# Four-layer graph network on 1354 nodes with top-p attention in layer four

A Trainium2 kernel in raw Bass, and a series of changes to it. Each change is traced through the code, then its result is given.

The kernel works on 11 row tiles of 128 nodes, and each engine runs its own program, much of it per-tile steps through `pipeline`; counting semaphores order the engines against each other. The tensor engine turns, projects, scores and gathers; the scalar engine evaluates exponentials and copies between PSUM and SBUF; the vector engine searches the top-p limits, keeps entries and normalises; `pool` stages queries, and `sp` loads weights and adjacency strips. In layer four the rounds `A0` and `A1` fill `E` with exponentials, find the limit `upper` per row, and keep the entries at or above it, with a branch `unsettled >= 1` for rows whose ties need counting. Beside them a diffusion product runs through `gather_t`, `scale_t`, `turn_t`, `copy_t`, `project_t` and `out_t`, with its first `T_FIRST` = 2 tiles in `A0` and the other 9 in `A1`. Several buffers, such as `L1S`, `ADJ`, `UW` and `UT`, are allocated in a scope that closes at once, so that they share bytes with the buffers allocated after them.

## The inputs

The reference program's inputs, by name, type and shape:

~~~text
x: float32 [1354, 256]
adj: float32 [1354, 1354]
L0_gnn_weight: float32 [256, 256]
L0_gnn_learnable_diag_1: float32 [256]
L0_gnn_bias: float32 [256]
L1_gnn_W_sa: float32 [256, 256]
L1_gnn_a_sa: float32 [1, 512]
L1_gnn_W_gcnb: float32 [256, 256]
L1_gnn_b_gcnb: float32 [256]
L1_gnn_Wa: float32 [1, 512]
L1_gnn_ba: float32 [1]
L1_gnn_Wb: float32 [1, 512]
L1_gnn_bb: float32 [1]
L2_gnn_W_stack: float32 [2, 256, 512]
L3_gnn_W1: float32 [256, 64]
L3_gnn_W2: float32 [64, 64]
L3_gnn_W3: float32 [256, 64]
L3_gnn_U1: float32 [2, 256, 256]
L3_gnn_U2: float32 [2, 256, 256]
L3_gnn_U3: float32 [2, 256, 256]
L3_gnn_gamma: float32 [256]
L3_gnn_beta: float32 [256]
~~~

## The kernel

This version passes the check below. Parts that the changes do not touch are left out, as marked.

~~~python
from contextlib import ExitStack
import concourse.bass as bass
from concourse import mybir
F32 = mybir.dt.float32
F32R = mybir.dt.float32r
U32 = mybir.dt.uint32
ALU = mybir.AluOpType
ACT = mybir.ActivationFunctionType
AX = mybir.AxisListType
P = 128
N = 1354
NT = -(-N // P)
NP = NT * P
D = 256
KB = D // P
BANK = 512
CHUNKS = [(c, min(BANK, N - c)) for c in range(0, N, BANK)]
LN_EPS = 1e-5
SLOPE = 0.01
P_NUC = 0.9
RT = 4
PIECES = [(0, 4), (4, 8), (8, NT)]
BASE_BITS = 0x38000000
TOP_BIT = 26
SEARCH_BITS = 27
COARSE_BITS = {"A0": 5, "A1": 8}
ACT_TILES = 4
T_BANKS = 5
LIFT = 2.0 ** 60
T_FIRST = 2
DVE_TILES = NT - ACT_TILES
PJ = {name: NT * k for k, name in enumerate(["L0", "L1", "L2a", "L2b", "L3q", "L3a"])}
GA = {name: NT * k for k, name in enumerate(["L0", "L1b", "L1a", "L2a", "L2b", "A0", "A1"])}
STR = {name: NT * k for k, name in enumerate(["L2a", "L2b", "A0", "A1"])}
GAL1A = [GA["L1b"] + 2 * t + 2 for t in range(NT)]
GAL1B = [GA["L1b"] + 2 * t + 1 for t in range(NT)]
SCO = {name: NT * k for k, name in enumerate(["L2a", "L2b", "A0", "A1"])}
MSK = {name: NT * k for k, name in enumerate(["L1a", "L2a", "L2b"])}
KEEP = {name: NT * k for k, name in enumerate(["A0", "A1"])}
WPREP = {name: k + 1 for k, name in enumerate(["L0", "L1", "L1r", "L2a", "L2b", "L3q", "L3a"])}
NORM = {name: k + 1 for k, name in enumerate(["L0", "L1", "L2", "L3", "end"])}
def wait(eng, sem, value):
    if isinstance(value, int) and value <= 0:
        return
    eng.wait_ge(sem, value)
def pipeline(eng, *steps, peel=3, first=0, ring=2):
    def turn(t, place, static):
        for lag, step in steps:
            if static and not 0 <= t - lag < NT:
                continue
            step(t - lag, (place - lag) % ring)
    for t in range(first, peel):
        turn(t, t % ring, True)
    if peel < NT:
        assert (NT - peel) % ring == 0
        with eng.Fori(peel, NT - ring + 1, ring) as t:
            for k in range(ring):
                turn(t + k, (peel + k) % ring, False)
    for t in range(NT, NT + max(lag for lag, _ in steps)):
        turn(t, t % ring, True)
# ... lines 61 to 68 left out
def build(nc, x, adjT, w0, d0, b0, w_sa, a_sa, w_gc, b_gc, wa, ba, wb, bb, w_l2, w1, w2, w3, u1, u2, u3, gamma,
          beta, out):
    with ExitStack() as ctx:
        def sb(name, shape, dt=F32, at=ctx):
            return at.enter_context(nc.sbuf_tensor(name, shape, dt))
        def sem(name):
            return ctx.enter_context(nc.semaphore(name))
        X = sb("x_rows", [P, NT, D])
        H = sb("h_rows", [P, NT, D])
        Y = sb("y_rows", [P, NT, D])
# ... lines 79 to 81 left out
        with ExitStack() as whole:
            FG = sb("feat_fb", [P, NT, 2 * D], F32, whole)
        FH = sb("feat_hi", [P, NT, D + 2], F32R)
        FL = sb("feat_lo", [P, NT, D + 2], F32R)
        sb("feat_rest", [P, 16])
        with ExitStack() as whole:
            L1S = sb("e_strip", [P, 2, NP], F32, whole)
            ADJ = sb("adj_strip", [P, 2, NT, P], F32, whole)
        SH = sb("strip_hi_buf", [P, 2, NT, P], F32R)
        SL = sb("strip_lo_buf", [P, 2, NT, P], F32R)
        TMP = sb("tmp", [P, NP])
        with ExitStack() as whole:
            UW = sb("u_weights", [P, KB, 4 * D], F32, whole)
        WH = sb("w_hi_buf", [P, KB, 520], F32R)
        WL = sb("w_lo_buf", [P, KB, 520], F32R)
# ... lines 97 to 101 left out
        stats = sb("stats", [P, NT, 6])
        mv = sb("mean_var", [P, NT, 2])
        var = sb("var_eps", [P, NT])
        std = sb("std", [P, NT])
        rstd = sb("rstd", [P, NT])
        nmr = sb("neg_mean_rstd", [P, NT])
        small = sb("small", [P, 34, NT])
        nmax, zsum, rz, rowsum, rrow, colsum, rcol = (small[:, k, :] for k in range(7))
        cut, mass, bits, cand, keep, zkept, rkept, target = (small[:, 7 + k, :] for k in range(8))
        den, rden, ra = (small[:, 15 + k, :] for k in range(3))
        nudged, relu_sum, sign_sum, upper, below, above, strict, ties, qlim, short, over, acc, open_, tied, bad, lifted = (
            small[:, 18 + k, :] for k in range(16))
        top8 = sb("top8", [P, 2, NT, 8])
        run9 = sb("run9", [P, 2, NT, 9])
        same_tile = sb("same_tile", [P, NT, 9])
        flags = sb("flags", [P, 3])
        real = sb("real_row", [P, 1])
        flag_i = sb("flag_int", [1, 3], U32)
# ... lines 120 to 130 left out
        with ExitStack() as scope:
            AT = sb("adj_t", [P, NT, NP], F32, scope)
            with ExitStack() as s1:
                SLB = sb("s_left", [P, NP], F32, s1)
# ... lines 135 to 141 left out
            with ExitStack() as s2:
                TH = sb("whs_t_hi", [P, 4, NP], F32R, s2)
                TL = sb("whs_t_lo", [P, 4, NP], F32R, s2)
                QH = sb("q_hi", [P, 2, KB, P], F32R, s2)
                QL = sb("q_lo", [P, 2, KB, P], F32R, s2)
                vrow = sb("vrow", [P, D], F32, s2)
        with ExitStack() as scope:
            E = sb("e_rows", [P, NT, N], F32, scope)
            with ExitStack() as s4:
                TQH = sb("qk_t_hi", [P, 2, NP], F32R, s4)
                TQL = sb("qk_t_lo", [P, 2, NP], F32R, s4)
            with ExitStack() as s5:
                EQ = sb("is_tie", [P, NT, N], mybir.dt.uint8, s5)
                UR = sb("u_rows_fb", [P, 2, 2 * D], F32, s5)
            sb("qk_hold", [P, 4 * NP], F32, scope)
            AQH = sb("aq_hi", [P, 2, P], F32R, scope)
            AQL = sb("aq_lo", [P, 2, P], F32R, scope)
            VQH = sb("wqk_hi", [P, KB, D], F32R, scope)
            VQL = sb("wqk_lo", [P, KB, D], F32R, scope)
            with ExitStack() as s6:
                UT = sb("u_turned_fb", [P, 2, 4 * KB, P], F32, s6)
            UA = sb("u_rows_a", [P, NT, D], F32, scope)
            ET2 = sb("kept_tile", [P, NP], F32, scope)
            gam = sb("gamma_bcast", [P, D], F32, scope)
            bet = sb("beta_bcast", [P, D], F32, scope)
        tie_row = [L1S[:, b, 0:N] for b in range(2)]
        kept_t = [TMP[:, :], ET2[:, :]]
        SC = ctx.enter_context(nc.psum_tensor("scores", [P, 3 * BANK], F32))
        TP = ctx.enter_context(nc.psum_tensor("turned_ps", [P, 3 * BANK], F32))
        OUT = [ctx.enter_context(nc.psum_tensor(f"out{b}", [P, BANK], F32)) for b in range(2)]
        pbank = [[SC[:, 0:BANK], SC[:, BANK:2 * BANK], SC[:, 2 * BANK:]],
                 [OUT[0][:, :], OUT[1][:, :], TP[:, 2 * BANK:]]]
        TPS = TP[:, 0:NP].rearrange("p (j i) -> p j i", j=NT)
# ... lines 175 to 199 left out
            "t_gathered", "t_scaled", "t_turned", "t_copied", "t_product", "t_done", "flag_read"))
        cand_ready, act_step = sem("cand_ready"), sem("act_step")
        flag_ready, flag_sum = sem("flag_ready"), sem("flag_sum")
        general = {name: sem(f"general_{name}") for name in KEEP}
        tie_step = {name: sem(f"tie_step_{name}") for name in KEEP}
        second_look = {name: sem(f"second_look_{name}") for name in KEEP}
        limit_ready, row_diff = sem("limit_ready"), sem("row_diff")
        pads = sem("pads")
        col_sums = sem("col_sums")
        dve_done = sem("dve_done")
        fin, x_beta = sem("final_rows"), sem("x_plus_beta")
        dve_mid, dve_tail, dve_seq = (sem(n) for n in ("dve_mid", "dve_tail", "dve_seq"))
        fin_a = sem("final_scaled")
        block = ctx.enter_context(nc.Block())
        def w_rows(w):
            return w.rearrange("(k p) n -> p k n", p=P)
        def jrows(tile):
            return tile[:, 0:NP].rearrange("p (j i) -> p j i", j=NT)
        def turned_bank(b):
# ... lines 219 to 229 left out
        def s_half(t):
            bank = pbank[0][t // 2] if t < 6 else TP[:, (t // 2 - 3) * BANK:(t // 2 - 2) * BANK]
            return bank[:, (t % 2) * D:(t % 2 + 1) * D]
# ... lines 233 to 239 left out
        def _(sp):
# ... lines 241 to 252 left out
            sp.wait_ge(turned, PJ["L0"] + NT)
            sp.dma_start(raw[:, :, 0:D], w_rows(w_gc)).then_inc(ld_w, 16)
            sp.dma_start(raw[:, :, D + 6:D + 6 + D], w_rows(w_sa)).then_inc(ld_w, 16)
            for c, (w, half) in enumerate([(wa, 0), (wb, 0), (wa, 1), (wb, 1)]):
                sp.dma_start(raw[:, :, D + c:D + c + 1],
                             w[0:1, half * D:(half + 1) * D].rearrange("a (k p) -> p k a", p=P),
                             allow_slow_non_contiguous=True).then_inc(ld_w, 16)
            sp.wait_ge(turned, PJ["L1"] + NT)
            sp.dma_start(raw[:, :, 0:64], w_rows(w1)).then_inc(ld_w, 16)
            sp.dma_start(raw[0:64, 0, 64:128], w2).then_inc(ld_w, 16)
            sp.wait_ge(w12_m, 1)
            sp.dma_start(raw[:, :, 0:2 * D], w_rows(w_l2[0])).then_inc(ld_w, 16)
            sp.wait_ge(strip_lo, STR["L2a"] + NT)
            sp.wait_ge(strip_hi, STR["L2a"] + NT)
            sp.dma_start(raw[:, :, 0:2 * D], w_rows(w_l2[1])).then_inc(ld_w, 16)
            sp.wait_ge(strip_lo, STR["L2b"] + NT)
            sp.wait_ge(strip_hi, STR["L2b"] + NT)
            sp.dma_start(raw[:, :, 128:192], w_rows(w3)).then_inc(ld_w, 16)
            sp.wait_ge(gather_read, GA["L2b"] + NT)
            sp.dma_start(gam[:, :], gamma.rearrange("(a n) -> a n", a=1).broadcast_to([P, D])).then_inc(ld_late, 16)
            sp.dma_start(bet[:, :], beta.rearrange("(a n) -> a n", a=1).broadcast_to([P, D])).then_inc(ld_late, 16)
            def adj_strips(read, tiles, place):
                for t in tiles:
                    for chain, tile in read(t):
                        sp.wait_ge(chain, tile)
                    sp.dma_start(ADJ[:, place(t) % 2, :, :],
                                 adjT[:, t * P:(t + 1) * P].rearrange("(j p) i -> p j i", p=P)
                                 ).then_inc(ld_strip[place(t) % 2], 16)
            def u_weights():
                for c, u in enumerate([u1[0], u2[0], u1[1], u2[1]]):
                    sp.dma_start(UW[:, :, c * D:(c + 1) * D], w_rows(u)).then_inc(ld_u, 16)
            sp.wait_ge(projected, PJ["L2b"] + NT)
            u_weights()
            sp.wait_ge(projected, PJ["L3q"] + NT)
            adj_strips(lambda t: [(s_gathered, t - 1)] if t >= 2 else [], range(NT), lambda t: t)
            adj_strips(lambda t: [(s_gathered, NT - 1 + t)], range(T_FIRST), lambda t: NT + t)
            sp.wait_ge(strip_turned, SCO["A0"] + NT)
            sp.dma_start(raw[:, :, 0:D], w_rows(u3[0])).then_inc(ld_w, 16)
            sp.dma_start(raw[:, :, D:2 * D], w_rows(u3[1])).then_inc(ld_w, 16)
            sp.wait_ge(projected, PJ["L3a"] + NT)
            u_weights()
            adj_strips(lambda t: [(t_gathered, t - 1)] if t >= T_FIRST + 2 else [], range(T_FIRST, NT), lambda t: NT + t)
            for k, (t0, t1) in enumerate(PIECES):
                sp.wait_ge(fin, k + 1)
                full = min(t1, N // P)
                sp.dma_start(out[t0 * P:full * P, :].rearrange("(t p) d -> p t d", p=P),
                             Y[:, t0:full, :]).then_inc(stored, 16)
            sp.dma_start(out[full * P:N, :], Y[0:N - full * P, full, :]).then_inc(stored, 16)
            sp.wait_ge(stored, 16 * (len(PIECES) + 1))
        LD = {}
# ... lines 303 to 307 left out
        def _(pool):
            pool.memset(ident[:, :], 0.0).then_inc(consts, 1)
            pool.memset(onezero[:, :, :], 0.0).then_inc(consts, 1)
            pool.wait_ge(consts, 2)
            pool.affine_select(out=ident[:, :], in_=ident[:, :], compare_op=ALU.not_equal, fill=1.0, base=0,
                               pattern=[[-1, P]], channel_multiplier=1).then_inc(consts, 1)
            pool.memset(onezero[:, :, 0:1], 1.0).then_inc(consts, 1)
            pool.memset(same_tile[:, :, 1:9], 1.0).then_inc(consts, 1)
            pool.memset(same_tile[:, :, 0:1], 0.0).then_inc(consts, 1)
            pool.affine_select(out=real[:, :], in_=onezero[:, 0, 1:2], compare_op=ALU.is_ge, fill=1.0,
                               base=-(N - (NT - 1) * P), pattern=[[0, 1]], channel_multiplier=1).then_inc(consts, 1)
            def stage_q(s0, kb, src_hi, src_lo, dst_hi, dst_lo):
                def step(t, b):
                    wait(pool, scored, s0 + t - 1)
                    pool.tensor_copy(dst_hi(b), src_hi[:, 0:kb, cols(t)])
                    pool.tensor_copy(dst_lo(b), src_lo[:, 0:kb, cols(t)]).then_inc(q_staged, 1)
                return step
            def q_l2(s0):
# ... lines 326 to 328 left out
            for name in ("L2a", "L2b"):
                pool.wait_ge(proj_read, PJ[name] + NT)
                pool.wait_ge(proj_hi, PJ[name] + NT)
                pipeline(pool, (0, q_l2(SCO[name])))
            for name, pj in (("A0", "L3q"), ("A1", "L3a")):
                pool.wait_ge(proj_read, PJ[pj] + NT)
                pool.wait_ge(proj_hi, PJ[pj] + NT)
                pipeline(pool, (0, q_a(SCO[name])))
                if name == "A0":
                    pool.wait_ge(h_rows, 2 * NT)
                    pool.tensor_copy(Y[:, :, :], H[:, :, :]).then_inc(y_from_h, 1)
                    pool.wait_ge(ld_late, 32)
                    pool.tensor_tensor(X[:, :, :], X[:, :, :], bet[:, :].rearrange("p (a d) -> p a d", a=1).broadcast_to(
                        [P, NT, D]), ALU.add).then_inc(x_beta, 1)
        @block.scalar
        def _(act):
            def split_w(name, dst, src):
                act.wait_ge(raw_ready, WPREP[name])
                act.activation(dst, src, ACT.Copy).then_inc(w_hi, 1)
# ... lines 348 to 352 left out
                def step(t, r):
                    wait(act, turned, p0 + t - 3)
                    act.activation(rows_in[:, r:r + 1, :], X[:, bass.ds(t, 1), :], ACT.Relu,
                                   bias=nmr[:, bass.ds(t, 1)], scale=rstd[:, bass.ds(t, 1)]).then_inc(staged, 1)
                return step
            def stage_copy(p0, src):
                def step(t, r):
                    wait(act, turned, p0 + t - 3)
                    act.activation(rows_in[:, r:r + 1, :], src[:, bass.ds(t, 1), :], ACT.Copy).then_inc(staged, 1)
                return step
            def turn(p0):
                def step(t, r):
                    wait(act, turned, p0 + t + 1)
                    wait(act, projected, p0 + t - 2 - r % 2)
                    act.activation(hT_H[:, :, r, :], turned_bank(r % 2), ACT.Copy).then_inc(turn_hi, 1)
                return step
            def evac(p0, *parts):
                def step(t, r):
                    wait(act, projected, p0 + t + 1)
                    ins = None
                    for part in parts:
                        done = part(t, r)
                        ins = ins if done is None else done
                    ins.then_inc(proj_hi, 1)
# ... lines 377 to 394 left out
                def step(t, b):
                    wait(act, masked, MSK[name] + t + 1)
                    wait(act, gathered, GA[name] + t - 1)
                    act.activation(SH[:, b, :, :], jrows(src[b]), ACT.Copy).then_inc(strip_hi, 1)
                return step
            def exp_l2(s0):
                def step(t, b):
                    wait(act, maxed, s0 + t + 1)
                    wait(act, strip_turned, s0 + t - 1)
                    act.activation(expt[b][:, 0:N], SC[:, 0:N], ACT.Exp, bias=nmax[:, bass.ds(t, 1)],
                                   accum_out=zsum[:, bass.ds(t, 1)]).then_inc(exped, 1)
# ... lines 406 to 476 left out
            def exp_a(s0):
                def step(t, b):
                    wait(act, maxed, s0 + t + 1)
                    act.activation(E[:, bass.ds(t, 1), :], [SC, TP][b][:, 0:N], ACT.Exp, bias=nmax[:, bass.ds(t, 1)],
                                   accum_out=zsum[:, bass.ds(t, 1)]).then_inc(exped, 1)
                return step
            def coarse(name):
                out2 = UA[:, :, :].rearrange("p t d -> p (t d)")
                before = COARSE_BITS["A0"] if name == "A1" else 0
                with act.Fori(0, COARSE_BITS[name], 1) as i:
                    act.wait_ge(cand_ready, i + (before + 1))
                    for k in range(2 * ACT_TILES):
                        t = DVE_TILES + k // 2
                        if k >= 2:
                            act.wait_ge(act_step, i * (2 * ACT_TILES) + (before * 2 * ACT_TILES + k - 1))
                        act.activation(out2[:, (k % 2) * N:(k % 2 + 1) * N], E[:, t, :],
                                       [ACT.Relu, ACT.Sign][k % 2], bias=nudged[:, t:t + 1],
                                       accum_out=[relu_sum, sign_sum][k % 2][:, t:t + 1]).then_inc(act_step, 1)
            def strip_of_turned(name):
                def step(t, b):
                    wait(act, strip_turned, SCO[name] + t + 1)
                    wait(act, gathered, GA[name] + t - 1)
                    act.activation(ADJ[:, b, :, :], turned_a[b], ACT.Copy).then_inc(strip_hi, 1)
                return step
            def diff_row(name):
                def step(t, b):
                    wait(act, kept, KEEP[name] + t)
                    wait(act, row_diff, KEEP[name] + t)
                    act.activation(tie_row[1], E[:, bass.ds(t, 1), :], ACT.Identity, bias=lifted[:, bass.ds(t, 1)],
                                   scale=LIFT).then_inc(row_diff, 1)
                return step
            def scale_s(t):
                act.wait_ge(s_gathered, min(t + 2 - t % 2, NT))
                act.activation(FG[:, t, 0:D], s_half(t), ACT.Copy, scale=rrow[:, t:t + 1])
                act.activation(FG[:, t, D:2 * D], s_half(t), ACT.Copy, scale=rcol[:, t:t + 1]).then_inc(s_scaled, 1)
            def scale_t(t):
                act.wait_ge(t_gathered, t + 1)
                if t >= 2:
                    act.wait_ge(t_turned, t - 1)
                act.activation(UR[:, t % 2, 0:D], t_bank(t)[:, 0:D], ACT.Copy, scale=rrow[:, t:t + 1])
                act.activation(UR[:, t % 2, D:2 * D], t_bank(t)[:, D:2 * D], ACT.Copy,
                               scale=rcol[:, t:t + 1]).then_inc(t_scaled, 1)
            def copy_t(t):
                act.wait_ge(t_turned, t + 1)
                if t >= 2:
                    act.wait_ge(t_product, t - 1)
                for b in range(2):
                    ins = act.activation(UT[:, t % 2, 2 * KB * b:2 * KB * (b + 1), :],
                                         OUT[b][:, :].rearrange("p (k i) -> p k i", k=2 * KB), ACT.Copy)
                ins.then_inc(t_copied, 1)
            def out_t(t):
                act.wait_ge(t_product, t + 1)
                act.activation(Y[:, t, :], t_z, ACT.Copy).then_inc(t_done, 1)
            def finish_t(t0, t1):
                scale_t(t0)
                for t in range(t0, t1):
                    if t + 1 < t1:
                        scale_t(t + 1)
                    copy_t(t)
                    out_t(t)
            pipeline(act, (0, exp_a(SCO["A0"])))
            coarse("A0")
            for t in range(NT):
                scale_s(t)
            finish_t(0, T_FIRST)
            act.wait_ge(projected, PJ["L3q"] + NT)
            act.wait_ge(limit_ready, 1)
            pipeline(act, (0, diff_row("A0")), (1, strip_of_turned("A0")))
            split_w("L3a", WH[:, :, 0:2 * D], raw[:, :, 0:2 * D])
            act.wait_ge(gather_read, GA["A0"] + NT)
            act.wait_ge(w_lo, WPREP["L3a"])
            project_rows(
                PJ["L3a"], stage_copy(PJ["L3a"], UA), copy_part(lambda t: H[:, bass.ds(t, 1), :], 0, D, D),
                turned_part(lambda c, n: TQH[:, :, bass.ds(c, n)], 1))
            pipeline(act, (0, exp_a(SCO["A1"])))
            coarse("A1")
            finish_t(T_FIRST, NT)
            act.wait_ge(projected, PJ["L3a"] + NT)
            act.wait_ge(limit_ready, 2)
            pipeline(act, (0, diff_row("A1")), (1, strip_of_turned("A1")))
            act.wait_ge(var_ready, NORM["end"])
            act.activation(std[:, :], var[:, :], ACT.Sqrt).then_inc(std_ready, 1)
            act.wait_ge(norm_ready, NORM["end"])
            def last(t):
                act.activation(Y[:, bass.ds(t, 1), :], Y[:, bass.ds(t, 1), :], ACT.Identity,
                               bias=nmr[:, bass.ds(t, 1)], scale=rstd[:, bass.ds(t, 1)]).then_inc(fin_a, 1)
            each_tile(act, last)
        @block.tensor
        def _(pe):
            def turn(p0):
                def step(t, r):
                    b = r % 2
                    wait(pe, staged, p0 + t + 1)
                    wait(pe, turn_hi, p0 + t - 1)
                    wait(pe, turn_lo, p0 + t - 1)
                    for k in range(KB):
                        ins = pe.transpose(TP[:, BANK * b + k * P:BANK * b + (k + 1) * P],
                                           rows_in[:, r, k * P:(k + 1) * P], ident[:, :])
                    ins.then_inc(turned, 1)
# ... lines 576 to 599 left out
                def step(t, r):
                    wait(pe, turn_lo, p0 + t + 1)
                    wait(pe, turn_hi, p0 + t + 1)
                    body(t, r).then_inc(projected, 1)
# ... lines 604 to 614 left out
                def step(t, b):
                    wait(pe, strip_hi, STR[name] + t + 1)
                    wait(pe, strip_lo, STR[name] + t + 1)
                    wait(pe, gather_read, GA[name] + t - 1)
                    for c0, fh, fl, n in groups:
                        for m, (left, right) in enumerate([(SH, fh), (SL, fh), (SH, fl)]):
                            for j in range(NT):
                                ins = pe.matmul(OUT[b][:, c0:c0 + n], left[:, b, j, :], right[:, j, 0:n],
                                                start=(m == 0 and j == 0), stop=(m == 2 and j == NT - 1))
                    ins.then_inc(gathered, 1)
# ... lines 625 to 646 left out
                def step(t, b):
                    wait(pe, strip_hi, STR[name] + t + 1)
                    wait(pe, gather_read, GA[name] + t - 1)
                    for j in range(NT):
                        ins = pe.matmul(OUT[b][:, 0:D], ADJ[:, b, j, :], H[:, j, :], start=(j == 0), stop=(j == NT - 1))
                    ins.then_inc(gathered, 1)
                return step
            def scores_l2(s0):
                def step(t, b):
                    wait(pe, q_staged, s0 + t + 1)
                    wait(pe, exped, s0 + t)
                    for c, n in CHUNKS:
                        for m, (q, k2) in enumerate([(QH, TH), (QL, TH), (QH, TL)]):
                            for k in range(KB):
                                ins = pe.matmul(SC[:, c:c + n], q[:, b, k, :], k2[:, KB + k, c:c + n],
                                                start=(m == 0 and k == 0), stop=(m == 2 and k == KB - 1))
                    ins.then_inc(scored, 1)
                return step
            def turn_l2(s0, m0):
                def step(t, b):
                    wait(pe, exped, s0 + t + 1)
                    wait(pe, masked, m0 + t)
                    for j in range(NT):
                        ins = pe.transpose(TP[:, j * P:(j + 1) * P], expt[b][:, j * P:(j + 1) * P], ident[:, :])
                    ins.then_inc(strip_turned, 1)
                return step
            def scores_a(s0):
                def step(t, b):
                    wait(pe, q_staged, s0 + t + 1)
                    wait(pe, exped, s0 + t - 1)
                    for c, n in CHUNKS:
                        for m, (q, k2) in enumerate([(AQH, TQH), (AQL, TQH), (AQH, TQL)]):
                            ins = pe.matmul([SC, TP][b][:, c:c + n], q[:, b, :], k2[:, 1, c:c + n], start=(m == 0),
                                            stop=(m == 2))
                    ins.then_inc(scored, 1)
                return step
            def turn_a(name):
                def step(t, b):
                    wait(pe, kept, KEEP[name] + t + 1)
                    wait(pe, strip_hi, STR[name] + t - 1)
                    for j in range(NT):
                        ins = pe.transpose(turned_a[b][:, j, :], kept_t[b][:, j * P:(j + 1) * P], ident[:, :])
                    ins.then_inc(strip_turned, 1)
# ... lines 690 to 732 left out
            for name in ("L2a", "L2b"):
                pe.wait_ge(w_lo, WPREP[name])
                pe.wait_ge(w12_d, 1)
                pe.wait_ge(gather_read, GA[name])
                pe.wait_ge(masked, MSK[name])
                if name != "L2a":
                    pe.wait_ge(exped, SCO[name])
                project_rows(PJ[name], proj_l2(PJ[name]))
                pe.wait_ge(proj_read, PJ[name] + NT)
                pe.wait_ge(proj_hi, PJ[name] + NT)
                pipeline(pe, (0, scores_l2(SCO[name])), (1, turn_l2(SCO[name], MSK[name])), (2, gather(name, one)))
            def gather_s(t):
                pe.wait_ge(ld_strip[t % 2], 16 * (t // 2 + 1))
                for j in range(NT):
                    pe.matmul(s_half(t), ADJ[:, t % 2, j, :], H[:, j, :], start=(j == 0), stop=False)
                pe.matmul(s_half(t), ident[:, :], H[:, t, :], start=False, stop=True).then_inc(s_gathered, 1)
            def gather_t(t):
                pe.wait_ge(ld_strip[(NT + t) % 2], 16 * ((NT + t) // 2 + 1))
                if t >= T_BANKS:
                    pe.wait_ge(t_scaled, t - T_BANKS + 1)
                for j in range(NT):
                    pe.matmul(t_bank(t), ADJ[:, (NT + t) % 2, j, :], FG[:, j, :], start=(j == 0), stop=False)
                pe.matmul(t_bank(t), ident[:, :], FG[:, t, :], start=False, stop=True).then_inc(t_gathered, 1)
            def turn_t(t):
                pe.wait_ge(t_scaled, t + 1)
# ... lines 758 to 763 left out
            def project_t(t):
                pe.wait_ge(t_copied, t + 1)
                if t >= 1:
                    pe.wait_ge(t_done, t)
                for c in range(4):
                    for k in range(KB):
                        pe.matmul(t_z, UT[:, t % 2, KB * c + k, :], UW[:, k, c * D:(c + 1) * D],
                                  start=(c == 0 and k == 0), stop=False)
                pe.matmul(t_z, ident[:, :], Y[:, t, :], start=False, stop=True).then_inc(t_product, 1)
            def raised(name, k):
                pe.wait_ge(flag_ready, 2 * (name == "A1") + k + 1)
                pe.matmul(flag_out[:, k:k + 1], onezero[:, 0, 0:1], flags[:, k:k + 1], start=True,
                          stop=True).then_inc(flag_sum, 1)
                pe.wait_ge(flag_read, 2 * (name == "A1") + k + 1)
# ... lines 778 to 787 left out
            for name, pj in (("A0", "L3q"), ("A1", "L3a")):
# ... lines 789 to 792 left out
                if name == "A0":
# ... lines 794 to 797 left out
                    for t in range(T_FIRST):
                        gather_t(t)
                    pe.wait_ge(ld_u, 16 * 4)
                    pe.wait_ge(y_from_h, 1)
                    for t in range(T_FIRST):
                        turn_t(t)
                    for t in range(T_FIRST):
                        project_t(t)
                    pe.wait_ge(t_done, T_FIRST)
                    raised(name, 0)
                    raised(name, 1)
                else:
                    pe.wait_ge(ld_u, 16 * 8)
                    for t in range(T_FIRST, T_FIRST + T_BANKS):
                        gather_t(t)
                    turn_t(T_FIRST)
                    for t in range(T_FIRST, NT):
                        if t + T_BANKS < NT:
                            gather_t(t + T_BANKS)
                        if t + 1 < NT:
                            turn_t(t + 1)
                        project_t(t)
                        if t == T_FIRST + 1:
                            pe.wait_ge(t_done, t + 1)
                            raised(name, 0)
                        if t == NT - 3:
                            pe.wait_ge(t_done, t + 1)
                            raised(name, 1)
                    pe.wait_ge(t_done, NT)
                pipeline(pe, (0, turn_a(name)), (1, gather_whole(name)))
                if name == "A0":
                    pe.wait_ge(w_lo, WPREP["L3a"])
                    pe.wait_ge(gather_read, GA["A0"] + NT)
                    project_rows(PJ["L3a"], proj_l3a)
        @block.vector
        def _(dve):
            seq = [0]
            def then(ins):
                seq[0] += 1
                ins.then_inc(dve_seq, 1)
                dve.wait_ge(dve_seq, seq[0])
            base = {}
            def chain(s, per_tile):
                b0_ = base.get(id(s), 0)
                base[id(s)] = b0_ + NT * per_tile
# ... lines 843 to 845 left out
                return link
            def stat(t, src):
                return dve.bn_stats(stats[:, bass.ds(t, 1), :], src[:, bass.ds(t, 1), :])
            def norm_stats(name):
# ... lines 850 to 861 left out
                def step(t, r):
                    wait(dve, turn_hi, p0 + t + 1)
                    wait(dve, projected, p0 + t - 2 - r % 2)
                    dve.tensor_tensor(hT_L[:, :, r, :], turned_bank(r % 2), hT_H[:, :, r, :].bitcast(F32),
                                      ALU.subtract).then_inc(turn_lo, 1)
# ... lines 867 to 871 left out
            def mark(s):
                tick().then_inc(s, 1)
            def evac(p0, body):
                def step(t, r):
                    wait(dve, projected, p0 + t + 1)
                    wait(dve, proj_hi, p0 + t + 1)
                    body(t, r).then_inc(proj_read, 1)
# ... lines 879 to 888 left out
            def read(g0, body):
                def step(t, b):
                    wait(dve, gathered, g0 + t + 1)
                    body(t, b).then_inc(gather_read, 1)
                return step
# ... lines 894 to 1060 left out
            for name in ("A0", "A1"):
# ... lines 1062 to 1128 left out
                def look_below(s, base):
# ... lines 1130 to 1155 left out
                    next_step(dve.tensor_tensor(m8, t8, wide(upper, 8), ALU.is_ge))
                    dve.tensor_reduce(acc, m8, AX.X, ALU.add).then_inc(s, 1)
                    next_step(dve.tensor_tensor(short, m8[:, :, 7], over, ALU.add), 2)
                    next_step(dve.tensor_tensor(acc, acc, short, ALU.add))
# ... lines 1160 to 1162 left out
                def mass_above(s, base, dst):
                    dve.tensor_tensor(m8, t8, wide(upper, 8), ALU.is_gt).then_inc(s, 1)
                    dve.wait_ge(s, base + 1)
                    dve.tensor_tensor(m8, m8, t8, ALU.mult).then_inc(s, 1)
# ... lines 1167 to 1174 left out
                    done(dve.tensor_reduce(flags[:, k:k + 1], flag, AX.X, ALU.max))
                    mark(flag_ready)
                    dve.wait_ge(flag_sum, 2 * n + k + 1)
                    dve.tensor_copy(flag_i[:, k:k + 1], flag_out[:, k:k + 1]).then_inc(flag_read, 1)
                    dve.wait_ge(flag_read, 2 * n + k + 1)
                    return dve.value_load(flag_i[0:1, k:k + 1], min_val=0, max_val=P)
                if n == 0:
                    then(dve.memset(flags[:, :], 0.0))
                seq[0] = look_below(dve_seq, seq[0])
                then(dve.tensor_tensor(open_, short, over, ALU.max))
                unsettled = raised_flag(0, open_, then)
                def settle_ties():
                    m = second_look[name]
                    m1 = mass_above(m, 0, strict)
                    m2 = look_below(m, m1)
                    m3 = mass_above(m, m2, above)
                    m4 = m3 + 5
                    for k, ins in enumerate([
                            lambda: dve.tensor_tensor(strict, strict, above, ALU.subtract),
                            lambda: dve.tensor_tensor(strict, strict, over, ALU.mult),
                            lambda: dve.tensor_tensor(strict, strict, above, ALU.add),
                            lambda: dve.tensor_tensor(tied, short, over, ALU.max),
                            lambda: dve.tensor_tensor(tied, tied, open_, ALU.mult)], 1):
                        ins().then_inc(m, 1)
                        dve.wait_ge(m, m3 + k)
                    for t in range(NT):
                        dve.tensor_scalar(EQ[:, t, :], E[:, t, :], upper[:, t:t + 1], 0.0, ALU.is_equal, ALU.add,
                                          accum_out=ties[:, t:t + 1]).then_inc(m, 1)
                    dve.wait_ge(m, m4 + NT)
                    m5 = m4 + NT
                    for k, (dst, left, right, op) in enumerate([
                            (acc, upper, ties, ALU.mult), (acc, acc, strict, ALU.add), (acc, acc, target, ALU.is_lt),
                            (bad, strict, target, ALU.is_ge), (bad, bad, acc, ALU.max), (bad, bad, tied, ALU.mult)], 1):
                        dve.tensor_tensor(dst, left, right, op).then_inc(m, 1)
                        dve.wait_ge(m, m5 + k)
                    m6 = [m5 + 6]
                    def step(ins):
                        m6[0] += 1
                        ins.then_inc(m, 1)
                        dve.wait_ge(m, m6[0])
                    any_bad = raised_flag(1, bad, step)
                    with dve.If(any_bad >= 1):
                        g = general[name]
                        b1 = search(g, SEARCH_BITS, 0, NT)
                        for t in range(NT):
                            if t >= 2:
                                dve.wait_ge(g, b1 + t - 1)
                            dve.scalar_tensor_tensor(out=kept_t[t % 2][:, 0:N], in0=E[:, t, :], scalar=cut[:, t:t + 1],
                                                     in1=E[:, t, :], op0=ALU.is_gt, op1=ALU.mult,
                                                     accum_out=strict[:, t:t + 1]).then_inc(g, 1)
                        for t in range(NT):
                            dve.tensor_scalar(EQ[:, t, :], E[:, t, :], cut[:, t:t + 1], None,
                                              ALU.is_equal).then_inc(g, 1)
                        dve.tensor_copy(upper, cut).then_inc(g, 1)
                        dve.memset(tied, 1.0).then_inc(g, 1)
                        dve.wait_ge(g, b1 + 2 * NT + 2)
                    s = tie_step[name]
                    dve.reciprocal(acc, upper).then_inc(s, 1)
                    dve.tensor_tensor(qlim, target, strict, ALU.subtract).then_inc(s, 1)
                    dve.tensor_scalar(tied, tied, -2.0 * N, 2.0 * N + 1.0, ALU.mult, ALU.add).then_inc(s, 1)
                    dve.wait_ge(s, 3)
                    dve.tensor_tensor(qlim, qlim, acc, ALU.mult).then_inc(s, 1)
                    dve.wait_ge(s, 4)
                    dve.tensor_tensor(qlim, qlim, tied, ALU.add).then_inc(s, 1)
                    dve.wait_ge(s, 5)
                def drop_ties(t):
                    s = tie_step[name]
                    dve.tensor_tensor_scan(tie_row[0], EQ[:, t, :], EQ[:, t, :], 0.0, ALU.add,
                                           ALU.max).then_inc(s, 1)
                    dve.wait_ge(s, 5 + 2 * t + 1)
                    dve.wait_ge(row_diff, KEEP[name] + t + 1)
                    dve.scalar_tensor_tensor(out=tie_row[1], in0=tie_row[0], scalar=qlim[:, t:t + 1],
                                             in1=tie_row[1], op0=ALU.is_lt, op1=ALU.add).then_inc(s, 1)
                    dve.wait_ge(s, 5 + 2 * t + 2)
                def keep_e(t, b):
                    wait(dve, strip_turned, SCO[name] + t - 1)
                    dve.scalar_tensor_tensor(out=kept_t[b][:, 0:N], in0=E[:, bass.ds(t, 1), :], scalar=one(upper, t),
                                             in1=E[:, bass.ds(t, 1), :], op0=ALU.is_ge, op1=ALU.mult,
                                             accum_out=one(zkept, t)).then_inc(kept, 1)
                link_a = chain(dve_tail, 1)
                link_y = chain(dve_mid, 1) if name == "A1" else None
                def read_a(t, b):
                    wait(dve, kept, KEEP[name] + t + 1)
                    link_a(t, 1, dve.reciprocal(one(rkept, t), one(zkept, t)))
                    if name == "A0":
                        return dve.tensor_scalar(row(UA, t), OUT[b][:, 0:D], one(rkept, t), None, ALU.mult)
                    dve.wait_ge(t_done, NT)
                    link_y(t, 1, dve.scalar_tensor_tensor(out=row(Y, t), in0=OUT[b][:, 0:D], scalar=one(rkept, t),
                                                          in1=row(Y, t), op0=ALU.mult, op1=ALU.add))
                    return stat(t, Y)
                def keep_untied(t, b):
                    drop_ties(t)
                    wait(dve, strip_turned, SCO[name] + t - 1)
                    dve.scalar_tensor_tensor(out=kept_t[b][:, 0:N], in0=tie_row[1], scalar=1.0, in1=E[:, t, :],
                                             op0=ALU.is_ge, op1=ALU.mult, accum_out=one(zkept, t)).then_inc(kept, 1)
                def set_limit():
                    dve.tensor_scalar(lifted, upper, -LIFT, None, ALU.mult).then_inc(limit_ready, 1)
                with dve.If(unsettled < 1):
                    set_limit()
                    mark(flag_ready)
                    mark(flag_read)
                    dve.wait_ge(t_done, T_FIRST)
                    pipeline(dve, (0, keep_e), (2, read(GA[name], read_a)), peel=NT)
                with dve.If(unsettled >= 1):
                    settle_ties()
                    set_limit()
                    dve.wait_ge(t_done, T_FIRST)
                    pipeline(dve, (0, keep_untied), (2, read(GA[name], read_a)), peel=NT)
                dve.wait_ge(gather_read, GA[name] + NT)
                if name == "A0":
                    dve.wait_ge(y_from_h, 1)
                    dve.wait_ge(ld_w, LD["L3a"])
                    mark(raw_ready)
# ... lines 1288 to 1296 left out
            for t0, t1 in PIECES:
                dve.wait_ge(fin_a, t1)
                then(dve.tensor_tensor(Y[:, t0:t1, :], Y[:, t0:t1, :],
                                       gam[:, :].rearrange("p (a d) -> p a d", a=1).broadcast_to([P, t1 - t0, D]),
                                       ALU.mult))
                dve.tensor_tensor(Y[:, t0:t1, :], Y[:, t0:t1, :], X[:, t0:t1, :], ALU.add).then_inc(fin, 1)
_ORDER = ["x", "adjT", "L0_gnn_weight", "L0_gnn_learnable_diag_1", "L0_gnn_bias", "L1_gnn_W_sa", "L1_gnn_a_sa",
          "L1_gnn_W_gcnb", "L1_gnn_b_gcnb", "L1_gnn_Wa", "L1_gnn_ba", "L1_gnn_Wb", "L1_gnn_bb", "L2_gnn_W_stack",
          "L3_gnn_W1", "L3_gnn_W2", "L3_gnn_W3", "L3_gnn_U1", "L3_gnn_U2", "L3_gnn_U3", "L3_gnn_gamma", "L3_gnn_beta"]
def kernel(**inputs):
# ... lines 1307 to 1318 left out
    for name in _ORDER:
        a = _np.ascontiguousarray(inputs[name])
        arrays[f"in_{name}"] = a
        args.append(nc.dram_tensor(f"in_{name}", a.shape, _mybir.dt.from_np(a.dtype), kind="ExternalInput").ap())
    args.append(nc.dram_tensor("out_rows", (N, D), _mybir.dt.float32, kind="ExternalOutput").ap())
# ... lines 1324 to 1327 left out
~~~

## The check

Each version is built for the chip and then run in the instruction-level simulator with its race detector on. The run must end, and the outputs must be finite and agree with the reference within bounds. A version can fail by a data race (a PSUM bank conflict among them), a semaphore race, a deadlock, NaN or inf, wrong values, a read of memory that it has not written, or a refusal by the build. The simulator fills memory that was never written with NaN and refuses most reads of bytes that still belong to an earlier tile.

## Change 1, to the kernel above

~~~diff
--- before.py
+++ after.py
@@ -87,6 +87,8 @@
         with ExitStack() as whole:
             L1S = sb("e_strip", [P, 2, NP], F32, whole)
             ADJ = sb("adj_strip", [P, 2, NT, P], F32, whole)
+        with ExitStack() as whole:
+            UT = sb("u_turned_fb", [P, 2, 4 * KB, P], F32, whole)
         SH = sb("strip_hi_buf", [P, 2, NT, P], F32R)
         SL = sb("strip_lo_buf", [P, 2, NT, P], F32R)
         TMP = sb("tmp", [P, NP])
@@ -158,8 +160,6 @@
             AQL = sb("aq_lo", [P, 2, P], F32R, scope)
             VQH = sb("wqk_hi", [P, KB, D], F32R, scope)
             VQL = sb("wqk_lo", [P, KB, D], F32R, scope)
-            with ExitStack() as s6:
-                UT = sb("u_turned_fb", [P, 2, 4 * KB, P], F32, s6)
             UA = sb("u_rows_a", [P, NT, D], F32, scope)
             ET2 = sb("kept_tile", [P, NP], F32, scope)
             gam = sb("gamma_bcast", [P, D], F32, scope)
@@ -271,27 +271,21 @@
             sp.wait_ge(gather_read, GA["L2b"] + NT)
             sp.dma_start(gam[:, :], gamma.rearrange("(a n) -> a n", a=1).broadcast_to([P, D])).then_inc(ld_late, 16)
             sp.dma_start(bet[:, :], beta.rearrange("(a n) -> a n", a=1).broadcast_to([P, D])).then_inc(ld_late, 16)
-            def adj_strips(read, tiles, place):
-                for t in tiles:
-                    for chain, tile in read(t):
-                        sp.wait_ge(chain, tile)
-                    sp.dma_start(ADJ[:, place(t) % 2, :, :],
-                                 adjT[:, t * P:(t + 1) * P].rearrange("(j p) i -> p j i", p=P)
-                                 ).then_inc(ld_strip[place(t) % 2], 16)
-            def u_weights():
-                for c, u in enumerate([u1[0], u2[0], u1[1], u2[1]]):
-                    sp.dma_start(UW[:, :, c * D:(c + 1) * D], w_rows(u)).then_inc(ld_u, 16)
-            sp.wait_ge(projected, PJ["L2b"] + NT)
-            u_weights()
+            def adj_strips(read):
+                for t in range(NT):
+                    if t >= 2:
+                        sp.wait_ge(read, t - 1)
+                    sp.dma_start(ADJ[:, t % 2, :, :], adjT[:, t * P:(t + 1) * P].rearrange("(j p) i -> p j i", p=P)
+                                 ).then_inc(ld_strip[t % 2], 16)
             sp.wait_ge(projected, PJ["L3q"] + NT)
-            adj_strips(lambda t: [(s_gathered, t - 1)] if t >= 2 else [], range(NT), lambda t: t)
-            adj_strips(lambda t: [(s_gathered, NT - 1 + t)], range(T_FIRST), lambda t: NT + t)
+            adj_strips(s_gathered)
             sp.wait_ge(strip_turned, SCO["A0"] + NT)
             sp.dma_start(raw[:, :, 0:D], w_rows(u3[0])).then_inc(ld_w, 16)
             sp.dma_start(raw[:, :, D:2 * D], w_rows(u3[1])).then_inc(ld_w, 16)
             sp.wait_ge(projected, PJ["L3a"] + NT)
-            u_weights()
-            adj_strips(lambda t: [(t_gathered, t - 1)] if t >= T_FIRST + 2 else [], range(T_FIRST, NT), lambda t: NT + t)
+            for c, u in enumerate([u1[0], u2[0], u1[1], u2[1]]):
+                sp.dma_start(UW[:, :, c * D:(c + 1) * D], w_rows(u)).then_inc(ld_u, 16)
+            adj_strips(t_gathered)
             for k, (t0, t1) in enumerate(PIECES):
                 sp.wait_ge(fin, k + 1)
                 full = min(t1, N // P)
@@ -316,6 +310,13 @@
             pool.memset(same_tile[:, :, 0:1], 0.0).then_inc(consts, 1)
             pool.affine_select(out=real[:, :], in_=onezero[:, 0, 1:2], compare_op=ALU.is_ge, fill=1.0,
                                base=-(N - (NT - 1) * P), pattern=[[0, 1]], channel_multiplier=1).then_inc(consts, 1)
+            def lo_of_tmp(name, src):
+                def step(t, b):
+                    wait(pool, strip_hi, STR[name] + t + 1)
+                    wait(pool, gathered, GA[name] + t - 1)
+                    pool.tensor_tensor(SL[:, b, :, :], jrows(src[b]), SH[:, b, :, :].bitcast(F32),
+                                       ALU.subtract).then_inc(strip_lo, 1)
+                return step
             def stage_q(s0, kb, src_hi, src_lo, dst_hi, dst_lo):
                 def step(t, b):
                     wait(pool, scored, s0 + t - 1)
@@ -820,10 +821,8 @@
                         if t == T_FIRST + 1:
                             pe.wait_ge(t_done, t + 1)
                             raised(name, 0)
-                        if t == NT - 3:
-                            pe.wait_ge(t_done, t + 1)
-                            raised(name, 1)
                     pe.wait_ge(t_done, NT)
+                    raised(name, 1)
                 pipeline(pe, (0, turn_a(name)), (1, gather_whole(name)))
                 if name == "A0":
                     pe.wait_ge(w_lo, WPREP["L3a"])
@@ -1258,7 +1257,6 @@
                     link_a(t, 1, dve.reciprocal(one(rkept, t), one(zkept, t)))
                     if name == "A0":
                         return dve.tensor_scalar(row(UA, t), OUT[b][:, 0:D], one(rkept, t), None, ALU.mult)
-                    dve.wait_ge(t_done, NT)
                     link_y(t, 1, dve.scalar_tensor_tensor(out=row(Y, t), in0=OUT[b][:, 0:D], scalar=one(rkept, t),
                                                           in1=row(Y, t), op0=ALU.mult, op1=ALU.add))
                     return stat(t, Y)
@@ -1273,12 +1271,12 @@
                     set_limit()
                     mark(flag_ready)
                     mark(flag_read)
-                    dve.wait_ge(t_done, T_FIRST)
+                    dve.wait_ge(t_done, T_FIRST if name == "A0" else NT)
                     pipeline(dve, (0, keep_e), (2, read(GA[name], read_a)), peel=NT)
                 with dve.If(unsettled >= 1):
                     settle_ties()
                     set_limit()
-                    dve.wait_ge(t_done, T_FIRST)
+                    dve.wait_ge(t_done, T_FIRST if name == "A0" else NT)
                     pipeline(dve, (0, keep_untied), (2, read(GA[name], read_a)), peel=NT)
                 dve.wait_ge(gather_read, GA[name] + NT)
                 if name == "A0":
~~~

The change moves `UT` in front of `SH`, has `sp` load `UW` and the second round of adjacency strips after the `L3a` projection only, adds `lo_of_tmp`, and moves `raised(name, 1)` and the `t_done` waits. Two things are to be checked: whether the `ld_strip` and `ld_u` counts awaited in the `A0` branch are reached without later tensor work, and whether each strip lands in the `ADJ` slot that `gather_t` reads.

After the `L3q` projection `sp` runs `adj_strips(s_gathered)`. Of its 11 strips six go to slot 0 and five to slot 1, so `ld_strip[1]` stands at 16 * 5 = 80. The next line is `sp.wait_ge(strip_turned, SCO["A0"] + NT)`, a count of 33. The two `L2` rounds leave `strip_turned` at 22, and the other 11 come from `turn_a("A0")`.

On the tensor engine `gather_t(0)` of the `A0` branch stands in front of `turn_a("A0")`. It waits for `ld_strip[1]` at 16 * (11 // 2 + 1) = 96. The sixth load into slot 1 belongs to `adj_strips(t_gathered)`, which `sp` issues behind its wait for 33. Each side waits for the other, and the run deadlocks. `pe.wait_ge(ld_u, 16 * 4)` would close the same circle a few lines later.

The slots disagree as well: the second round sends tile 0 to `ADJ[:, 0]`, while `gather_t(0)` reads `ADJ[:, 1]`. No strip of that round has been issued when the tensor engine stops, so the deadlock is met first.

Verdict: it deadlocks.

Result: the version deadlocked.

~~~text
DeadlockException: Deadlock detected!
simulate(): machine quiescent with 51 timeline(s) still parked — deadlock:
  core 0 I-116: parked on SemWait { wait: SyncWait { sync_type: semaphore, id: 136, ant_name: Some("strip_turned"), wait_mode: sem_ge_imm, wait_value: Some(33), wait_reg: None }, receive_overhead_ns: 0 }
  core 0 I-1315: parked on SemWait { wait: SyncWait { sync_type: semaphore, id: 152, ant_name: Some("t_gathered"), wait_mode: sem_ge_imm, wait_value: Some(1), wait_reg: None }, receive_overhead_ns: 8 }
  core 0 I-1316: parked on DeviceAcquire { device: Engine { engine: Activation, component: WAIT_STAGE }, role: OTHER, parts: DeviceParts { mask: 65535, mode: 0 } }
  core 0 I-1318: parked on DeviceAcquire { device: Engine { engine: Activation, component: WAIT_STAGE }, role: OTHER, parts: DeviceParts { mask: 65535, mode: 0 } }
[cut]
~~~

## Change 2, to the kernel above

~~~diff
--- before.py
+++ after.py
@@ -527,21 +527,12 @@
             def out_t(t):
                 act.wait_ge(t_product, t + 1)
                 act.activation(Y[:, t, :], t_z, ACT.Copy).then_inc(t_done, 1)
-            def finish_t(t0, t1):
-                scale_t(t0)
-                for t in range(t0, t1):
-                    if t + 1 < t1:
-                        scale_t(t + 1)
-                    copy_t(t)
-                    out_t(t)
             pipeline(act, (0, exp_a(SCO["A0"])))
             coarse("A0")
             for t in range(NT):
                 scale_s(t)
-            finish_t(0, T_FIRST)
             act.wait_ge(projected, PJ["L3q"] + NT)
-            act.wait_ge(limit_ready, 1)
-            pipeline(act, (0, diff_row("A0")), (1, strip_of_turned("A0")))
+            pipeline(act, (0, strip_of_turned("A0")))
             split_w("L3a", WH[:, :, 0:2 * D], raw[:, :, 0:2 * D])
             act.wait_ge(gather_read, GA["A0"] + NT)
             act.wait_ge(w_lo, WPREP["L3a"])
@@ -550,10 +541,14 @@
                 turned_part(lambda c, n: TQH[:, :, bass.ds(c, n)], 1))
             pipeline(act, (0, exp_a(SCO["A1"])))
             coarse("A1")
-            finish_t(T_FIRST, NT)
+            scale_t(0)
+            for t in range(NT):
+                if t + 1 < NT:
+                    scale_t(t + 1)
+                copy_t(t)
+                out_t(t)
             act.wait_ge(projected, PJ["L3a"] + NT)
-            act.wait_ge(limit_ready, 2)
-            pipeline(act, (0, diff_row("A1")), (1, strip_of_turned("A1")))
+            pipeline(act, (0, strip_of_turned("A1")))
             act.wait_ge(var_ready, NORM["end"])
             act.activation(std[:, :], var[:, :], ACT.Sqrt).then_inc(std_ready, 1)
             act.wait_ge(norm_ready, NORM["end"])
@@ -747,7 +742,7 @@
                     pe.matmul(s_half(t), ADJ[:, t % 2, j, :], H[:, j, :], start=(j == 0), stop=False)
                 pe.matmul(s_half(t), ident[:, :], H[:, t, :], start=False, stop=True).then_inc(s_gathered, 1)
             def gather_t(t):
-                pe.wait_ge(ld_strip[(NT + t) % 2], 16 * ((NT + t) // 2 + 1))
+                pe.wait_ge(ld_strip[t % 2], 16 * ([NT - NT // 2, NT // 2][t % 2] + t // 2 + 1))
                 if t >= T_BANKS:
                     pe.wait_ge(t_scaled, t - T_BANKS + 1)
                 for j in range(NT):
~~~

The change drops `finish_t` and `diff_row` from the scalar engine, runs `scale_t`, `copy_t` and `out_t` for all tiles after `coarse("A1")`, and rewrites the `ld_strip` wait in `gather_t`. Two things are to be checked: whether `t_done` can reach `T_FIRST` for the tensor and vector waits of `A0`, and whether the new wait covers the load into `ADJ[:, (NT + t) % 2]`.

`out_t` raises `t_done`, and the scalar engine now calls `scale_t`, `copy_t` and `out_t` after `coarse("A1")`. Ahead of them stands `strip_of_turned("A0")`, whose first step waits for `strip_turned` at 22 + 1 = 23. The 23rd increment comes from `turn_a("A0")`. In the `A0` branch the tensor engine reaches that only after `turn_t(0)`, `project_t(0)` and `pe.wait_ge(t_done, T_FIRST)`. `turn_t(0)` waits for `t_scaled` at 1, from `scale_t(0)`. The tensor engine waits for `scale_t(0)`, and the scalar engine waits in front of it for `turn_a`: a deadlock, with `t_done` at 0.

For t = 0 the new wait asks `ld_strip[0]` for 16 * (6 + 1) = 112, but the strip it reads is the sixth load of slot 1, counted as 96 on `ld_strip[1]`. It names the other slot's semaphore. `sp` issues both loads once `s_gathered` reaches 10 and 11, so 96 and 112 arrive and `turn_t(0)` is reached. For t = 10 it asks slot 0 for 192 against 11 loads, 176; that second hang lies in `A1`, behind the first.

Verdict: it deadlocks.

Result: the version deadlocked.

~~~text
DeadlockException: Deadlock detected!
simulate(): machine quiescent with 22 timeline(s) still parked — deadlock:
  Core 0: PE waits for ACT, ACT waits for PE.
  The program has branches, so an instruction said to be still to come may never run.
  Core 0: PE is stuck at I-4438 (Matmult, kernel.py:757): t_scaled (Sem153) is 0 and must be >= 1. ACT I-1539 (Activation, kernel.py:517) would add 1, but comes 107 instructions after
~~~

## Change 3, to the kernel above

~~~diff
--- before.py
+++ after.py
@@ -87,6 +87,8 @@
         with ExitStack() as whole:
             L1S = sb("e_strip", [P, 2, NP], F32, whole)
             ADJ = sb("adj_strip", [P, 2, NT, P], F32, whole)
+        with ExitStack() as whole:
+            UT = sb("u_turned_fb", [P, 2, 4 * KB, P], F32, whole)
         SH = sb("strip_hi_buf", [P, 2, NT, P], F32R)
         SL = sb("strip_lo_buf", [P, 2, NT, P], F32R)
         TMP = sb("tmp", [P, NP])
@@ -158,8 +160,6 @@
             AQL = sb("aq_lo", [P, 2, P], F32R, scope)
             VQH = sb("wqk_hi", [P, KB, D], F32R, scope)
             VQL = sb("wqk_lo", [P, KB, D], F32R, scope)
-            with ExitStack() as s6:
-                UT = sb("u_turned_fb", [P, 2, 4 * KB, P], F32, s6)
             UA = sb("u_rows_a", [P, NT, D], F32, scope)
             ET2 = sb("kept_tile", [P, NP], F32, scope)
             gam = sb("gamma_bcast", [P, D], F32, scope)
@@ -820,10 +820,8 @@
                         if t == T_FIRST + 1:
                             pe.wait_ge(t_done, t + 1)
                             raised(name, 0)
-                        if t == NT - 3:
-                            pe.wait_ge(t_done, t + 1)
-                            raised(name, 1)
                     pe.wait_ge(t_done, NT)
+                    raised(name, 1)
                 pipeline(pe, (0, turn_a(name)), (1, gather_whole(name)))
                 if name == "A0":
                     pe.wait_ge(w_lo, WPREP["L3a"])
@@ -1258,7 +1256,6 @@
                     link_a(t, 1, dve.reciprocal(one(rkept, t), one(zkept, t)))
                     if name == "A0":
                         return dve.tensor_scalar(row(UA, t), OUT[b][:, 0:D], one(rkept, t), None, ALU.mult)
-                    dve.wait_ge(t_done, NT)
                     link_y(t, 1, dve.scalar_tensor_tensor(out=row(Y, t), in0=OUT[b][:, 0:D], scalar=one(rkept, t),
                                                           in1=row(Y, t), op0=ALU.mult, op1=ALU.add))
                     return stat(t, Y)
@@ -1273,12 +1270,12 @@
                     set_limit()
                     mark(flag_ready)
                     mark(flag_read)
-                    dve.wait_ge(t_done, T_FIRST)
+                    dve.wait_ge(t_done, T_FIRST if name == "A0" else NT)
                     pipeline(dve, (0, keep_e), (2, read(GA[name], read_a)), peel=NT)
                 with dve.If(unsettled >= 1):
                     settle_ties()
                     set_limit()
-                    dve.wait_ge(t_done, T_FIRST)
+                    dve.wait_ge(t_done, T_FIRST if name == "A0" else NT)
                     pipeline(dve, (0, keep_untied), (2, read(GA[name], read_a)), peel=NT)
                 dve.wait_ge(gather_read, GA[name] + NT)
                 if name == "A0":
~~~

The change allocates `UT` in front of `SH` instead of in front of `UA`, calls `raised(name, 1)` of `A1` after all tiles, and moves the `t_done` wait from `read_a` ahead of the pipelines. Two things are to be checked: whether no access to `L1S` or `SH` falls between `copy_t` and `project_t`, and whether `t_done` reaches `NT` without vector work queued behind that wait.

`UT` takes 2 * 8 * 128 * 4 = 8192 bytes per partition and lies over the start of `L1S` and `SH`, 11264 bytes each. The `L2` gathers read `SH` before `turn_t(0)` in the tensor program, and matmuls finish in program order (the Trainium skill, "TensorE: Matmul & The Clock Gate"), so `copy_t(0)`, which awaits `t_turned`, comes after them. `L1S` serves as `tie_row`. `diff_row` follows the last `out_t` of each `finish_t`, which awaits `t_product`, and `drop_ties` stands behind `t_done`. `copy_t(2)` follows `strip_of_turned("A0")`, which awaits `strip_turned` at 33, hence `kept` at 11. No tie row is touched between `copy_t` and `project_t`.

`out_t` gives `t_done` 2 counts in `A0` and 9 in `A1`, together `NT` = 11. On the way the tensor engine needs `flag_ready` and `flag_read` at 3 for `raised(name, 0)`; `raised_flag(0, open_, then)` supplies both before either branch. `raised(name, 1)` needs `flag_ready` at 4, raised ahead of the vector wait on both branches. That wait ends, and `read_a` then updates `Y` after all 11 `out_t`.

Verdict: it passes the check.

Result: the version passed the check.

## Change 4, on top of change 3

~~~diff
--- before.py
+++ after.py
@@ -26,7 +26,6 @@
 COARSE_BITS = {"A0": 5, "A1": 8}
 ACT_TILES = 4
 T_BANKS = 5
-LIFT = 2.0 ** 60
 T_FIRST = 2
 DVE_TILES = NT - ACT_TILES
 PJ = {name: NT * k for k, name in enumerate(["L0", "L1", "L2a", "L2b", "L3q", "L3a"])}
@@ -107,12 +106,12 @@
         std = sb("std", [P, NT])
         rstd = sb("rstd", [P, NT])
         nmr = sb("neg_mean_rstd", [P, NT])
-        small = sb("small", [P, 34, NT])
+        small = sb("small", [P, 33, NT])
         nmax, zsum, rz, rowsum, rrow, colsum, rcol = (small[:, k, :] for k in range(7))
         cut, mass, bits, cand, keep, zkept, rkept, target = (small[:, 7 + k, :] for k in range(8))
         den, rden, ra = (small[:, 15 + k, :] for k in range(3))
-        nudged, relu_sum, sign_sum, upper, below, above, strict, ties, qlim, short, over, acc, open_, tied, bad, lifted = (
-            small[:, 18 + k, :] for k in range(16))
+        nudged, relu_sum, sign_sum, upper, below, above, strict, ties, qlim, short, over, acc, open_, tied, bad = (
+            small[:, 18 + k, :] for k in range(15))
         top8 = sb("top8", [P, 2, NT, 8])
         run9 = sb("run9", [P, 2, NT, 9])
         same_tile = sb("same_tile", [P, NT, 9])
@@ -203,7 +202,6 @@
         general = {name: sem(f"general_{name}") for name in KEEP}
         tie_step = {name: sem(f"tie_step_{name}") for name in KEEP}
         second_look = {name: sem(f"second_look_{name}") for name in KEEP}
-        limit_ready, row_diff = sem("limit_ready"), sem("row_diff")
         pads = sem("pads")
         col_sums = sem("col_sums")
         dve_done = sem("dve_done")
@@ -498,13 +496,6 @@
                     wait(act, gathered, GA[name] + t - 1)
                     act.activation(ADJ[:, b, :, :], turned_a[b], ACT.Copy).then_inc(strip_hi, 1)
                 return step
-            def diff_row(name):
-                def step(t, b):
-                    wait(act, kept, KEEP[name] + t)
-                    wait(act, row_diff, KEEP[name] + t)
-                    act.activation(tie_row[1], E[:, bass.ds(t, 1), :], ACT.Identity, bias=lifted[:, bass.ds(t, 1)],
-                                   scale=LIFT).then_inc(row_diff, 1)
-                return step
             def scale_s(t):
                 act.wait_ge(s_gathered, min(t + 2 - t % 2, NT))
                 act.activation(FG[:, t, 0:D], s_half(t), ACT.Copy, scale=rrow[:, t:t + 1])
@@ -540,8 +531,7 @@
                 scale_s(t)
             finish_t(0, T_FIRST)
             act.wait_ge(projected, PJ["L3q"] + NT)
-            act.wait_ge(limit_ready, 1)
-            pipeline(act, (0, diff_row("A0")), (1, strip_of_turned("A0")))
+            pipeline(act, (0, strip_of_turned("A0")))
             split_w("L3a", WH[:, :, 0:2 * D], raw[:, :, 0:2 * D])
             act.wait_ge(gather_read, GA["A0"] + NT)
             act.wait_ge(w_lo, WPREP["L3a"])
@@ -552,8 +542,7 @@
             coarse("A1")
             finish_t(T_FIRST, NT)
             act.wait_ge(projected, PJ["L3a"] + NT)
-            act.wait_ge(limit_ready, 2)
-            pipeline(act, (0, diff_row("A1")), (1, strip_of_turned("A1")))
+            pipeline(act, (0, strip_of_turned("A1")))
             act.wait_ge(var_ready, NORM["end"])
             act.activation(std[:, :], var[:, :], ACT.Sqrt).then_inc(std_ready, 1)
             act.wait_ge(norm_ready, NORM["end"])
@@ -1239,11 +1228,13 @@
                     s = tie_step[name]
                     dve.tensor_tensor_scan(tie_row[0], EQ[:, t, :], EQ[:, t, :], 0.0, ALU.add,
                                            ALU.max).then_inc(s, 1)
-                    dve.wait_ge(s, 5 + 2 * t + 1)
-                    dve.wait_ge(row_diff, KEEP[name] + t + 1)
+                    dve.wait_ge(s, 5 + 3 * t + 1)
                     dve.scalar_tensor_tensor(out=tie_row[1], in0=tie_row[0], scalar=qlim[:, t:t + 1],
-                                             in1=tie_row[1], op0=ALU.is_lt, op1=ALU.add).then_inc(s, 1)
-                    dve.wait_ge(s, 5 + 2 * t + 2)
+                                             in1=EQ[:, t, :], op0=ALU.is_ge, op1=ALU.mult).then_inc(s, 1)
+                    dve.wait_ge(s, 5 + 3 * t + 2)
+                    dve.scalar_tensor_tensor(out=E[:, t, :], in0=tie_row[1], scalar=-2.0, in1=E[:, t, :],
+                                             op0=ALU.mult, op1=ALU.add).then_inc(s, 1)
+                    dve.wait_ge(s, 5 + 3 * t + 3)
                 def keep_e(t, b):
                     wait(dve, strip_turned, SCO[name] + t - 1)
                     dve.scalar_tensor_tensor(out=kept_t[b][:, 0:N], in0=E[:, bass.ds(t, 1), :], scalar=one(upper, t),
@@ -1261,20 +1252,14 @@
                     return stat(t, Y)
                 def keep_untied(t, b):
                     drop_ties(t)
-                    wait(dve, strip_turned, SCO[name] + t - 1)
-                    dve.scalar_tensor_tensor(out=kept_t[b][:, 0:N], in0=tie_row[1], scalar=1.0, in1=E[:, t, :],
-                                             op0=ALU.is_ge, op1=ALU.mult, accum_out=one(zkept, t)).then_inc(kept, 1)
-                def set_limit():
-                    dve.tensor_scalar(lifted, upper, -LIFT, None, ALU.mult).then_inc(limit_ready, 1)
+                    keep_e(t, b)
                 with dve.If(unsettled < 1):
-                    set_limit()
                     mark(flag_ready)
                     mark(flag_read)
                     dve.wait_ge(t_done, T_FIRST if name == "A0" else NT)
                     pipeline(dve, (0, keep_e), (2, read(GA[name], read_a)), peel=NT)
                 with dve.If(unsettled >= 1):
                     settle_ties()
-                    set_limit()
                     dve.wait_ge(t_done, T_FIRST if name == "A0" else NT)
                     pipeline(dve, (0, keep_untied), (2, read(GA[name], read_a)), peel=NT)
                 dve.wait_ge(gather_read, GA[name] + NT)
~~~

The change removes `diff_row`, `lifted`, `limit_ready` and `row_diff`, and has `drop_ties` mark surplus ties on the vector engine and subtract 2 from them in `E` before `keep_e`. Two things are to be checked: whether exactly the surplus ties fall below `upper` with no other reader of `E` affected, and whether `strip_of_turned` stays ordered after every earlier use of `ADJ` without the removed waits.

The scan leaves the running tie count in `tie_row[0]`; `tie_row[1]` becomes (count >= `qlim`) * `EQ`, which is 1 only at a surplus tie. Untied rows have 2 * 1354 + 1 = 2709 added to `qlim`, above any count. The third instruction turns a surplus tie from `upper` into `upper` - 2, which `keep_e` rejects. Each of the three raises `tie_step` and is awaited at 5 + 3 * t + 1, + 2 and + 3. Earlier readers of `E` are done: `settle_ties` awaits its own, behind all earlier vector reads, and `coarse` precedes the `out_t` behind `t_done`, each on a strict FIFO queue (the Trainium skill, "PSUM — Partial Sum Buffer"). `exp_a` of `A1` refills `E` after `gather_read` reaches 66, hence after `kept` reaches 11.

`strip_of_turned` waits for `strip_turned` at `SCO[name] + t + 1`. The tensor engine starts `turn_a` after `t_done` has reached 2 or 11, so every `gather_t` issued so far has read `ADJ`, and each had awaited its load. Reuse of a slot waits for `gathered` at `GA[name] + t - 1`, the gather of tile t - 2. The removed waits ordered nothing else in `ADJ`.

Verdict: it passes the check.

Result: the version passed the check.

## Change 5, on top of change 3

~~~diff
--- before.py
+++ after.py
@@ -1241,7 +1241,7 @@
                                            ALU.max).then_inc(s, 1)
                     dve.wait_ge(s, 5 + 2 * t + 1)
                     dve.wait_ge(row_diff, KEEP[name] + t + 1)
-                    dve.scalar_tensor_tensor(out=tie_row[1], in0=tie_row[0], scalar=qlim[:, t:t + 1],
+                    dve.scalar_tensor_tensor(out=tie_row[0], in0=tie_row[0], scalar=qlim[:, t:t + 1],
                                              in1=tie_row[1], op0=ALU.is_lt, op1=ALU.add).then_inc(s, 1)
                     dve.wait_ge(s, 5 + 2 * t + 2)
                 def keep_e(t, b):
@@ -1262,7 +1262,7 @@
                 def keep_untied(t, b):
                     drop_ties(t)
                     wait(dve, strip_turned, SCO[name] + t - 1)
-                    dve.scalar_tensor_tensor(out=kept_t[b][:, 0:N], in0=tie_row[1], scalar=1.0, in1=E[:, t, :],
+                    dve.scalar_tensor_tensor(out=kept_t[b][:, 0:N], in0=tie_row[0], scalar=1.0, in1=E[:, t, :],
                                              op0=ALU.is_ge, op1=ALU.mult, accum_out=one(zkept, t)).then_inc(kept, 1)
                 def set_limit():
                     dve.tensor_scalar(lifted, upper, -LIFT, None, ALU.mult).then_inc(limit_ready, 1)
~~~

The change makes `drop_ties` write its final row to `tie_row[0]`, in place over the scan result, and makes `keep_untied` read `tie_row[0]` instead of `tie_row[1]`. Two things are to be checked: whether the next tile's `tensor_tensor_scan` overwrites `tie_row[0]` only after `keep_untied` has read it, and whether the in-place `scalar_tensor_tensor` reads each element of `tie_row[0]` before writing it.

`keep_untied` of tile t now reads `tie_row[0]` as `in0` and raises `kept` to `KEEP[name] + t + 1`. The next writer of `tie_row[0]` is the `tensor_tensor_scan` that opens `drop_ties(t + 1)`. From t = 2 on `pipeline` places `read_a` of tile t - 2 between them; for t = 0 and 1 nothing stands there, so no wait separates the read of tile 0 from the scan of tile 1. `dve.wait_ge(row_diff, KEEP[name] + t + 1)` stands after the scan. In the version it starts from, the row read was `tie_row[1]`, whose next writer `diff_row` awaits `kept` for that read; the scan has no such wait.

Both instructions sit on the vector queue, but the Trainium skill ("VectorE: DVE Perf Modes") calls the drain between two of them a start-to-start gap and no data-visibility fence. The scan's write of `e_strip` bytes is unordered against the read before it: a data race.

The in-place `scalar_tensor_tensor` is in order. Its `out` and `in0` are the same row element for element, and `dve.wait_ge(s, 5 + 2 * t + 1)` has awaited the scan. The row compared with 1.0 holds the right sum.

Verdict: it fails with a data race.

Result: the version failed with a data race.

~~~text
RaceCondition: Single-core race (core 0)
WRITE(e_strip) without proper synchronization with prior op READ(e_strip) which is DVE instruction #1048, but this WRITE is only synchronized with DVE instructions through #1047.
Prior Instruction I-8446 : DVE TensorScalarPtr wait:S[strip_turned]>=32 out=[dt.float32@tmp_set:[[1408, 128], [1, 1354]], dt.float32@small_set+132:[[374, 128], [1, 1]]] in=[dt.float32@e_strip_set:[[2816, 128], [1, 1354]], 1, dt.float32@e_rows_set:[[14894, 128], [1, 1354]]] op0=AluOpType.is_ge reverse0=False op1=AluOpType.mult reverse1=False apply_transpose=False is_tensor_scalar_addr=False is_scalar_tensor_tensor=True is_tensor_tensor_scan=False negate_second_output=False  update:S[kept]++1
[cut]
~~~
